# A change to a kernel

A Trainium2 kernel in raw Bass for eight cores. Each change is traced through the code before it is run; then its result is given, and at the end why.

## The inputs

From the reference program:

~~~python
kernel_name = 'mk_recurrent_d1_jaxref_1024_415e88'
~~~

The reference program's inputs, by name, type and shape, before any split over the cores:

~~~text
L0_attn_x: float32 [8, 4096, 1024]
L0_attn_W_qkv: float32 [1024, 3072]
L0_attn_b_qkv: float32 [3072]
L0_attn_ln_w: float32 [1024]
L0_attn_ln_b: float32 [1024]
L0_ffn_wqkv: float32 [2, 1024, 1536]
L0_ffn_q_scale: float32 [2, 64]
L0_ffn_k_scale: float32 [2, 64]
L0_ffn_wo: float32 [2, 512, 1024]
L0_ffn_ln_g: float32 [2, 1024]
L0_ffn_ln_b: float32 [2, 1024]
L0_ffn_w1: float32 [2, 1024, 5460]
L0_ffn_b1: float32 [2, 5460]
L0_ffn_w2: float32 [2, 2730, 1024]
L0_ffn_b2: float32 [2, 1024]
~~~

## The kernel

This version passes the check below. Parts that the changes do not touch are left out, as marked.

~~~python
import numpy as np
import ml_dtypes
import concourse.bass as bass
import concourse.mybir as mybir
from concourse.bass_utils import run_bass_kernel_spmd
from contextlib import ExitStack
F32 = mybir.dt.float32
BF16 = mybir.dt.bfloat16
AF = mybir.ActivationFunctionType
ALU = mybir.AluOpType
AX = mybir.AxisListType
NT = 4096
D = 1024
NKC = 8
WIN = 512
NW = NT // WIN
HEADS = 8
DH = 64
HID = 2730
PAIRS = 22
NTC = 8
NSTEP = 2 * NW
BF = ml_dtypes.bfloat16
# ... lines 24 to 96 left out
NCOLS = 48 + 4 * PAIRS
# ... lines 98 to 108 left out
UNIT_AT = {0: 0, 1: 1, 3: 2, 4: 3, 6: 4, 7: 5, 9: 6, 10: 7, 12: 8, 13: 9, 15: 10, 16: 11}
ADD_AT = {1: 0, 2: 1, 4: 2, 5: 3, 7: 4, 8: 5, 10: 6, 11: 7}
RS_AT = {5: 0, 11: 1}
MUL_AT = {6: 0, 7: 1, 8: 2, 9: 3, 12: 4, 13: 5, 14: 6, 15: 7}
TR_AT = {8: 0, 9: 1, 10: 2, 11: 3, 14: 4, 15: 5, 17: 6, 18: 7}
LN_ORDER = (0, 5, 1, 2, 6, 3, 7, 4)
LN_DVE = (0, 1, 2, 3, 4)
LN_POOL = (5, 6, 7)
def chunks_of(n):
    return CH4 if n % NW == 0 else CH5
def nch(n):
    return len(chunks_of(n))
def pv_slot(n):
    return PV_SLOT4 if n % NW == 0 else PV_SLOT5
CB = [0]
for _n in range(NSTEP):
    CB.append(CB[-1] + 4 * nch(_n))
def fill_edges(n):
    per = [80 // (4 * nch(n))] * (4 * nch(n)) if 0 <= n < NSTEP else []
    rest = [6, 16, 8, 66] if per else [176]
    e = [0]
    for x in per + rest:
        e.append(e[-1] + x)
    return e
def groups_done(n, pos):
    e = fill_edges(n)
    return [c for c in range(8) if e[pos] < 22 * (c + 1) <= e[pos + 1]]
def nbands(tc):
    return max(0, tc * 4 - 2)
def bands(tc):
    jjs = [j for j in range(tc * 4 - 2, tc * 4 + 2) if 0 <= j < 32]
    return jjs + ([30, 31] if tc == NTC - 1 else [])
def build_program():
# ... lines 142 to 144 left out
    dr["x"] = nc.dram_tensor("x", [NT, D], F32, kind="ExternalInput").ap()
    dr["out"] = nc.dram_tensor("out", [NT, D], F32, kind="ExternalOutput").ap()
# ... lines 147 to 156 left out
    ]:
        dr[nm] = nc.dram_tensor(nm, shp, dt, kind="ExternalInput").ap()
    dr["w1s"] = nc.dram_tensor("w1s", [2, PAIRS, 128, 2048], BF16, kind="Internal").ap()
    dr["w2s"] = nc.dram_tensor("w2s", [2, 8, 128, PAIRS * 128], BF16, kind="Internal").ap()
    dr["wqs"] = nc.dram_tensor("wqs", [D, 3 * D], BF16, kind="Internal").ap()
    dr["xnTd"] = nc.dram_tensor("xnTd", [NKC, 128, NT], BF16, kind="Internal").ap()
    dr["wqks"] = nc.dram_tensor("wqks", [2, 3, 128, 4096], BF16, kind="Internal").ap()
    base = -(-nc.sbuf_base // 32) * 32
    def at(name, shape, dtype, off):
        return nc.alloc_sbuf_tensor_at(name, shape, dtype, offset=base + off)
    def sem(name):
        return es.enter_context(nc.semaphore(name))
    yl = at("yl", [128, 4, NT], BF16, 0)
    yh = at("yh", [128, 4, NW, WIN + 1], BF16, 32768)
    o = 65600
    ident = at("ident", [128, 128], BF16, o)
# ... lines 173 to 182 left out
    W = [at(f"W{i}", [128, 8, 512], BF16, R2 + 8192 * i) for i in range(2)]
# ... lines 184 to 187 left out
    kT = [at(f"kT{i}", [128, 4, 512], BF16, o + 12288 + 4096 * i) for i in range(2)]
    vt = [at(f"vt{i}", [128, 4, 192], BF16, o + 20480 + 1536 * i) for i in range(8)]
    tab = at("tab", [128, 4, 4, DH], F32, o + 32768)
    o += 36864
# ... lines 192 to 218 left out
    PS = ps2.enter_context(nc.psum_tensor("ps", [128, 8, 512], F32))
    ps2.close()
    ps3s = ExitStack()
    ps3 = [ps3s.enter_context(nc.psum_tensor(f"ps3_{i}", [128, 512], F32)) for i in range(7)]
    ps_tb3 = ps3s.enter_context(nc.psum_tensor("ps_tb3", [128, 1024], BF16))
    ps3s.close()
    p3o = [p2]
    def sb3(name, shape, dtype):
        t = at(name, shape, dtype, p3o[0])
        n = 4 if dtype == F32 else 2
        for d in shape[1:]:
            n *= d
        p3o[0] += -(-n // 32) * 32
        return t
# ... lines 233 to 248 left out
    t_half = sb3("p3th", [128, 512], BF16)
    tmp3 = sb3("p3tmp", [128, 512], BF16)
    g_sb = sb3("p3g", [128, 1024], BF16)
    sg_sb = sb3("p3sg", [128, 1024], BF16)
    out_sb = [sb3(f"p3out{i}", [128, D], F32) for i in range(2)]
    osq = [sb3(f"osq{i}", [128, 1], F32) for i in range(2)]
    orow = {nm: sb3(f"p3o{nm}", [128, 1], F32)
            for nm in ("s1", "s1b", "mean", "m2", "var")}
    assert base + p3o[0] <= nc.sbuf_usable_end
    d_const, ini, d_spill, d_l1, d_wqs = [
        sem(n) for n in ("d_const", "ini", "d_spill", "d_l1", "d_wqs")]
    d_cq = sem("d_cq")
    d_c1 = [sem(f"d_c1{i}") for i in range(6)]
    d_c2 = [sem(f"d_c2{i}") for i in range(2)]
    d_wo = sem("d_wo")
    d_x = [sem(f"d_x{i}") for i in range(8)]
    p1_sq, p1_s1, p1_var, p1_ex, p1_nb, p1_xn, p1_tr, p1_ev = [
        sem(n) for n in ("p1_sq", "p1_s1", "p1_var", "p1_ex", "p1_nb", "p1_xn", "p1_tr", "p1_ev")]
    d_W = [sem(f"d_W{i}") for i in range(2)]
    d_tab = sem("d_tab")
    d_w1 = [sem(f"d_w1{i}") for i in range(4)]
    d_w2 = [sem(f"d_w2{i}") for i in range(2)]
    (pe_a, pe_t, pe_w1, pe_s, pe_pv, pe_wo, pe_st, pe_w2) = [sem(n) for n in (
        "pe_a", "pe_t", "pe_w1", "pe_s", "pe_pv", "pe_wo", "pe_st", "pe_w2")]
    (a_sq, a_cp, a_v, a_rs, a_ge, a_ex, a_dn, a_ysq, a_ln, a_h2) = [sem(n) for n in (
        "a_sq", "a_cp", "a_v", "a_rs", "a_ge", "a_ex", "a_dn", "a_ysq", "a_ln", "a_h2")]
    (v_ss, v_mx, v_ra, v_qn, v_tr, v_ff, v_mk, v_o, v_y, v_yc, v_ln, v_e, v_f, v_c0) = [
        sem(n) for n in ("v_ss", "v_mx", "v_ra", "v_qn", "v_tr", "v_ff", "v_mk", "v_o", "v_y",
                         "v_yc", "v_ln", "v_e", "v_f", "v_c0")]
    (p_tab, p_t1, p_t2, p_e, p_f) = [sem(n) for n in ("p_tab", "p_t1", "p_t2", "p_e", "p_f")]
    d_row3 = sem("d_row3")
    d_xn3 = [sem(f"d_xn3{i}") for i in range(2)]
    d_x2 = [sem(f"d_x2{i}") for i in range(4)]
    d_ws = [sem(f"d_ws{i}") for i in range(8)]
    d_v3 = [sem(f"d_v3{i}") for i in range(3)]
    d_out = [sem(f"d_out{i}") for i in range(2)]
    (pe_q3, a_q3, pe_v3, v_v3, pe_bs, v_sT, pe_o3, a_os, ln_o, v_th, p_m3, p_a3,
     pe_tb, a_si, v_sg, v_out) = [sem(n) for n in (
         "pe_q3", "a_q3", "pe_v3", "v_v3", "pe_bs", "v_sT", "pe_o3", "a_os", "ln_o",
         "v_th", "p_m3", "p_a3", "pe_tb", "a_si", "v_sg", "v_out")]
    CONSTS = [(ident, "ident_bf"), (ones_m, "ones_mean"), (mask_pf, "mask_pf"),
              (eps, "eps_col"), (cols, "cols"), (qk_sc, "qk_sc")]
    NCONST = 16 * len(CONSTS)
    def flat(t):
        a = t[:]
        if len(a.shape) == 2:
            return a
        if len(a.shape) == 3:
            return a.rearrange("p a b -> p (a b)")
        return a.rearrange("p a b c -> p (a b c)")
    def ycur(kc, w, t0, n):
        if kc < 4:
            return yl[:, kc, w * WIN + t0:w * WIN + t0 + n]
        return yh[:, kc - 4, w, 1 + t0:1 + t0 + n]
    def hv(kc, w, t0, n):
        if kc < 4:
            return yl[:, kc, w * WIN + t0:w * WIN + t0 + n]
        return yh[:, kc - 4, w, t0:t0 + n]
    def ntok(kc, t0, n):
        return ycur(kc, t0 // WIN, t0 % WIN, n)
    def lg_c(l, kc):
        return cols[:, LG0 + l * 8 + kc:LG0 + l * 8 + kc + 1]
    def lb_c(l, kc):
        return cols[:, LB0 + l * 8 + kc:LB0 + l * 8 + kc + 1]
    def b2_c(l, c):
        return cols[:, B20 + l * 8 + c:B20 + l * 8 + c + 1]
    def b1_c(l, ga, k):
        i = B10 + (l * 2 + ga) * PAIRS + k
        return cols[:, i:i + 1]
    def sp_W(sp, n, r):
        if n < NW:
            sp.wait_ge(d_cq, 48)
        else:
            sp.wait_ge(d_l1, 16 * 11)
        if r < 2:
            if n:
                sp.wait_ge(pe_pv, CB[n])
        else:
            sp.wait_ge(pe_a, n * 12 + 4)
        sp.dma_start(out=flat(W[r % 2]), in_=dr["wqks"][n // NW, r]).then_inc(d_W[r % 2], 16)
    def sp_tab(sp, n):
        if n:
            sp.wait_ge(p_t2, n * 16)
        sp.dma_start(out=flat(tab), in_=dr["tabs"][n % NW]).then_inc(d_tab, 16)
    def sp_w1(sp, s, k):
        K = s * PAIRS + k
        if s == 0:
            sp.wait_ge(d_c1[k // 4], 16)
        if K >= 4:
            sp.wait_ge(pe_w1, 2 * (K - 3))
        sp.dma_start(out=flat(w1sl[K % 4]), in_=dr["w1s"][s // NW, k]).then_inc(d_w1[K % 4], 16)
    def sp_w2(sp, s, c):
        C = s * 8 + c
        if s == 0:
            sp.wait_ge(d_c2[c // 4], 16)
        if C >= 2:
            sp.wait_ge(pe_w2, C - 1)
        sp.dma_start(out=flat(w2sl[C % 2]), in_=dr["w2s"][s // NW, c]).then_inc(d_w2[C % 2], 16)
    def sp_prog(sp):
        for it in range(32):
            if it >= 8:
                sp.wait_ge(p1_xn, it - 7)
            sp.dma_start(out=x_sb[it % 8][:], in_=dr["x"][it * 128:(it + 1) * 128, :]
                         ).then_inc(d_x[it % 8], 16)
        sp_W(sp, 0, 0)
        sp_W(sp, 0, 1)
        sp_tab(sp, 0)
        sp.wait_ge(p1_ev, 32)
        for kc in range(4):
            sp.dma_start(out=dr["xnTd"][kc], in_=yl[:, kc, :]).then_inc(d_spill, 16)
            sp.dma_start(out=dr["xnTd"][4 + kc].rearrange("p (w t) -> p w t", w=NW),
                         in_=yh[:, kc, :, 1:WIN + 1]).then_inc(d_spill, 16)
        for s in range(-1, NSTEP):
            n = s + 1
            if n < NSTEP:
                if s >= 0:
                    for k in range(4, 10):
                        sp_w1(sp, s, k)
                sp_W(sp, n, 2)
                if n == NW:
                    sp.wait_ge(d_l1, 16 * 11)
            if s >= 0:
                for k in range(10 if n < NSTEP else 4, PAIRS):
                    sp_w1(sp, s, k)
                for c in range(2):
                    sp_w2(sp, s, c)
            if n < NSTEP:
                for k in range(4):
                    sp_w1(sp, n, k)
            if s >= 0:
                for c in range(2, 6):
                    sp_w2(sp, s, c)
            if n + 1 < NSTEP:
                sp_tab(sp, n + 1)
                sp_W(sp, n + 1, 0)
                sp_W(sp, n + 1, 1)
            if s >= 0:
                for c in range(6, 8):
                    sp_w2(sp, s, c)
        sp.wait_ge(v_yc, 128)
        sp.wait_ge(d_wqs, 128)
        sp.wait_ge(d_row3, 80)
        for kc in range(1, NKC, 2):
            sp.dma_start(out=xnT2[0][kc][:], in_=dr["xnTd"][kc, :, 0:512]
                         ).then_inc(d_xn3[0], 16)
        for tc in range(NTC):
            for g in range(4):
                for kc in range(NKC):
                    n = tc * 32 + g * 8 + kc
                    if n >= 8:
                        sp.wait_ge(pe_q3, n - 7)
                    sp.dma_start(out=wslab[kc][:],
                                 in_=dr["wqs"][kc * 128:(kc + 1) * 128, g * 512:(g + 1) * 512]
                                 ).then_inc(d_ws[kc], 16)
            for n in range(tc * 16, tc * 16 + 16):
                if n >= 3:
                    sp.wait_ge(pe_v3, n - 2)
                kc = n % 8
                sp.dma_start(out=vslab[n % 3][:],
                             in_=dr["wqs"][kc * 128:(kc + 1) * 128, 2048:3072]
                             ).then_inc(d_v3[n % 3], 16)
            if tc + 1 < NTC:
                if tc >= 1:
                    sp.wait_ge(pe_v3, tc * 16)
                for kc in range(1, NKC, 2):
                    sp.dma_start(out=xnT2[(tc + 1) % 2][kc][:],
                                 in_=dr["xnTd"][kc, :, (tc + 1) * 512:(tc + 2) * 512]
                                 ).then_inc(d_xn3[(tc + 1) % 2], 16)
            for it in bands(tc):
                sp.wait_ge(v_out, it + 1)
                sp.dma_start(out=dr["out"][it * 128:(it + 1) * 128, :], in_=out_sb[it % 2][:]
                             ).then_inc(d_out[it % 2], 16)
        sp.wait_ge(d_out[0], 16 * 16)
        sp.wait_ge(d_out[1], 16 * 16)
    def pool_wo(pl, l):
        if l:
            pl.wait_ge(pe_wo, 64)
        pl.dma_start(out=flat(wo_sb), in_=dr["wo"][l]).then_inc(d_wo, 16)
    def pool_cast(pl, i):
        if i < 3:
            pl.dma_start(out=dr["wqks"][1, i], in_=dr["wqkv"][1, i]).then_inc(d_l1, 16)
        elif i < 9:
            a, b = (i - 3) * 4, min(PAIRS, (i - 2) * 4)
            pl.dma_start(out=dr["w1s"][1, a:b].rearrange("k p f -> (k p) f"),
                         in_=dr["w1"][1, a:b].rearrange("k p f -> (k p) f")).then_inc(d_l1, 16)
        elif i < 11:
            a = (i - 9) * 4
            pl.dma_start(out=dr["w2s"][1, a:a + 4].rearrange("k p f -> (k p) f"),
                         in_=dr["w2"][1, a:a + 4].rearrange("k p f -> (k p) f")
                         ).then_inc(d_l1, 16)
        else:
            kc = i - 11
            pl.dma_start(out=dr["wqs"][kc * 128:(kc + 1) * 128, :],
                         in_=dr["W_qkv"][kc * 128:(kc + 1) * 128, :]).then_inc(d_wqs, 16)
    def pool_prog(pl):
        for t, nm in CONSTS:
            pl.dma_start(out=flat(t), in_=dr[nm]).then_inc(d_const, 16)
        for r in range(3):
            pl.dma_start(out=dr["wqks"][0, r], in_=dr["wqkv"][0, r]).then_inc(d_cq, 16)
        pool_wo(pl, 0)
        for g in range(6):
            a, b = g * 4, min(PAIRS, g * 4 + 4)
            pl.dma_start(out=dr["w1s"][0, a:b].rearrange("k p f -> (k p) f"),
                         in_=dr["w1"][0, a:b].rearrange("k p f -> (k p) f")
                         ).then_inc(d_c1[g], 16)
        for g in range(2):
            pl.dma_start(out=dr["w2s"][0, 4 * g:4 * g + 4].rearrange("k p f -> (k p) f"),
                         in_=dr["w2"][0, 4 * g:4 * g + 4].rearrange("k p f -> (k p) f")
                         ).then_inc(d_c2[g], 16)
        for i in range(8):
            pl.memset(vt[i][:, :, 64:128], 1.0).then_inc(ini, 1)
        pl.memset(yh[:, :, 0, 0:1], 0.0).then_inc(ini, 1)
        pl.wait_ge(d_const, NCONST)
        for s in range(-1, NSTEP):
            n = s + 1
            if n >= NSTEP:
                break
            l = n // NW
            if n == NW:
                pool_wo(pl, 1)
            if 1 <= n <= 10:
                pool_cast(pl, 2 * n - 2)
                if 2 * n - 1 < 19:
                    pool_cast(pl, 2 * n - 1)
            pl.wait_ge(d_tab, 16 * (n + 1))
            for i in range(4):
                pl.tensor_tensor(out=tab[:, i], in0=tab[:, i],
                                 in1=qk_sc[:, l, i, :].unsqueeze(1).to_broadcast([128, 4, DH]),
                                 op=ALU.mult).then_inc(p_tab, 1)
            pl.wait_ge(p_tab, 4 * n + 4)
            for i in range(8):
                I = n * 8 + i
                q4 = qc[i % 2][:].rearrange("p (h t c) -> p h t c", t=2, c=32)
                t4 = t2[:].rearrange("p (h t c) -> p h t c", t=2, c=32)
                ta = tab[:, 2 * (i // 4), i % 4, :]
                tb = tab[:, 2 * (i // 4) + 1, i % 4, :]
                pl.wait_ge(a_cp, I + 1)
                if I:
                    pl.wait_ge(v_ra, I)
                pl.tensor_tensor(out=t1[:].rearrange("p (h d) -> p h d", d=DH),
                                 in0=qc[i % 2][:].rearrange("p (h d) -> p h d", d=DH),
                                 in1=ta.unsqueeze(1).to_broadcast([128, 8, DH]),
                                 op=ALU.mult).then_inc(p_t1, 1)
                for t in range(2):
                    pl.tensor_tensor(out=t4[:, :, t, :], in0=q4[:, :, 1 - t, :],
                                     in1=tb[:, 32 * t:32 * t + 32].unsqueeze(1)
                                     .to_broadcast([128, 8, 32]),
                                     op=ALU.mult).then_inc(p_t2, 1)
            for j, kc in enumerate(LN_POOL):
                J = n * 3 + j
                e = efp[j % 2]
                if j == 0:
                    pl.wait_ge(v_ln, 2 * n + 2)
                if j >= 2:
                    pl.wait_ge(a_h2, n * 8 + LN_ORDER.index(LN_POOL[j - 2]) + 1)
                pl.tensor_tensor(out=e[:], in0=hv(kc, n % NW, 0, 512), in1=rs[:],
                                 op=ALU.mult).then_inc(p_e, 1)
                pl.wait_ge(p_e, J + 1)
                pl.tensor_tensor(out=e[:], in0=e[:], in1=nb[:], op=ALU.subtract
                                 ).then_inc(p_f, 1)
        pl.wait_ge(v_yc, 128)
        for t, nm in [(lnw_bc, "lnw_bc"), (lnb_bc, "lnb_bc"), (bv_bc, "bqv_bc"),
                      (mask_band, "mask_band"), (bqkv_cols, "bqkv_cols")]:
            pl.dma_start(out=t[:], in_=dr[nm]).then_inc(d_row3, 16)
        pl.wait_ge(d_row3, 80)
        for it in range(32):
            for half in range(2):
                n = it * 2 + half
                hs = slice(half * 512, (half + 1) * 512)
                pl.wait_ge(v_th, n + 1)
                if n:
                    pl.wait_ge(p_a3, n)
                pl.tensor_mul(out=tmp3[:], in0=t_half[:], in1=lnw_bc[:, hs]).then_inc(p_m3, 1)
                pl.wait_ge(p_m3, n + 1)
                if it >= 2:
                    pl.wait_ge(v_sg, it - 1)
                pl.tensor_add(out=s_nat[it % 2][:, hs], in0=tmp3[:], in1=lnb_bc[:, hs]
                              ).then_inc(p_a3, 1)
    def pe_pair(pe, s, k):
        K = s * PAIRS + k
        pe.wait_ge(d_w1[K % 4], 16 * (K // 4 + 1))
        if k < 2:
            if s:
                pe.wait_ge(v_yc, s * 8 - 1 if k == 0 else s * 8)
        else:
            pe.wait_ge(v_ff, K - 1)
        for ga in range(2):
            if k == 0 and ga == 1 and s:
                pe.wait_ge(v_yc, s * 8)
            for j, kc in enumerate(LN_ORDER):
                if k == 0 and ga == 0:
                    pe.wait_ge(a_h2, s * 8 + j + 1)
                mm = pe.matmul(out=PS[:, 2 * (k % 2) + ga, :],
                               lhsT=w1sl[K % 4][:, kc, ga * 128:(ga + 1) * 128],
                               rhs=h2n[:, kc, :], start=(j == 0), stop=(j == 7))
            mm.then_inc(pe_w1, 1)
    def pe_unit(pe, n, u):
        r, tt = divmod(u, 4)
        w = n % NW
        if tt == 0:
            pe.wait_ge(d_W[r % 2], 16 * (2 * n + 1 + (r == 2)) if r % 2 == 0 else 16 * (n + 1))
        if u == 0:
            pe.wait_ge(a_h2, n * 8)
        elif u >= 3:
            q = u - 3
            if q < 8:
                pe.wait_ge(a_cp, n * 8 + q + 1)
            else:
                pe.wait_ge(a_v, n * 4 + q - 7)
        for kc in range(NKC):
            mm = pe.matmul(out=PS[:, 4 + u % 3, :], lhsT=hv(kc, w, tt * 128, 128),
                           rhs=W[r % 2][:, kc, :], start=(kc == 0), stop=(kc == NKC - 1))
        mm.then_inc(pe_a, 1)
    def pe_tr(pe, n, i):
        I = n * 8 + i
        pe.wait_ge(v_qn, I + 1)
        if i:
            pe.wait_ge(v_tr, I)
        for p in range(4):
            mm = pe.matmul(out=PS[:, 7, p * 128:(p + 1) * 128],
                           lhsT=qn[i % 2][:, p * 128:(p + 1) * 128], rhs=ident[:],
                           start=True, stop=True)
        mm.then_inc(pe_t, 1)
    def pe_chunk(pe, n, j):
        p, ci = divmod(j, nch(n))
        b = 4 + 2 * (j % 2)
        if j == 0:
            pe.wait_ge(v_tr, n * 8 + 8)
            pe.wait_ge(a_v, n * 4 + 4)
        if j >= 2:
            pe.wait_ge(a_ex, CB[n] + j - 1)
        for jt, a, e in chunks_of(n)[ci][0]:
            src = kT[(n + 1 + jt // 4) % 2]
            for hh in range(2):
                mm = pe.matmul(out=PS[:, b + hh, a:e],
                               lhsT=src[hh * 64:hh * 64 + 64, p,
                                        (jt % 4) * 128:(jt % 4) * 128 + 128],
                               rhs=qT[hh * 64:hh * 64 + 64, p, a:e], start=True, stop=True)
        mm.then_inc(pe_s, 1)
    def pe_pvp(pe, n, p, ci):
        N = nch(n)
        if ci == 0:
            if p:
                pe.wait_ge(v_o, n * 8 + 2 * p)
            else:
                pe.wait_ge(a_v, n * 4 + 4)
                if n >= 1:
                    pe.wait_ge(v_ff, (n - 1) * PAIRS + PAIRS)
        pe.wait_ge(v_mk, CB[n] + p * N + ci + 1)
        for jt, a, e in chunks_of(n)[ci][0]:
            vv = vt[((n + 1 + jt // 4) % 2) * 4 + jt % 4]
            for hh in range(2):
                mm = pe.matmul(out=PS[:, 2 + hh, a:e], lhsT=vv[:, p, 64 * hh:64 * hh + 128],
                               rhs=pT[(p % 2) * 5 + ci][:, hh, a:e], start=(jt == 4),
                               stop=(ci == N - 1 and e == 512))
        mm.then_inc(pe_pv, 1)
    def pe_fill(pe, s, a, b):
        for m in range(a, b):
            c, fk = divmod(m, PAIRS)
            C = s * 8 + c
            if fk == 0:
                pe.wait_ge(d_w2[C % 2], 16 * (C // 2 + 1))
                if c >= 2:
                    pe.wait_ge(v_yc, C - 1)
                else:
                    pe.wait_ge(v_ff, s * PAIRS + PAIRS - 1)
            if fk == PAIRS - 1 and c == 0:
                pe.wait_ge(v_ff, s * PAIRS + PAIRS)
            mm = pe.matmul(out=PS[:, c % 2, :], lhsT=w2sl[C % 2][:, fk, :], rhs=ffn[:, fk, :],
                           start=(fk == 0), stop=(fk == PAIRS - 1))
            if fk == PAIRS - 1:
                mm.then_inc(pe_w2, 1)
    def pe_wop(pe, n):
        if n % NW == 0:
            pe.wait_ge(d_wo, 16 * (n // NW + 1))
        pe.wait_ge(v_o, n * 8 + 8)
        for c in range(NKC):
            if c >= 2:
                pe.wait_ge(v_y, n * 8 + c - 1)
            for p in range(4):
                mm = pe.matmul(out=PS[:, 2 + c % 2, :], lhsT=wo_sb[:, p, c * 128:(c + 1) * 128],
                               rhs=o_asm[:, p, :], start=(p == 0), stop=(p == 3))
            mm.then_inc(pe_wo, 1)
    def pe_stats(pe, n):
        pe.wait_ge(a_ex, CB[n + 1])
        for kc in range(NKC):
            pe.wait_ge(v_y, n * 8 + kc + 1)
            pe.matmul(out=PS[:, 4, :], lhsT=ones_m[:], rhs=hv(kc, n % NW, 0, 512),
                      start=(kc == 0), stop=(kc == NKC - 1))
            pe.wait_ge(a_ysq, n * 8 + kc + 1)
            pe.matmul(out=PS[:, 5, :], lhsT=ones_m[:], rhs=ysq[kc % 2][:],
                      start=(kc == 0), stop=(kc == NKC - 1)).then_inc(pe_st, 1)
    def pe_prog(pe):
        pe.wait_ge(d_const, NCONST)
        for it in range(32):
            pe.wait_ge(p1_xn, it + 1)
            if it >= 4:
                pe.wait_ge(p1_ev, it - 3)
            for kc in range(NKC):
                mm = pe.matmul(out=PS[:, 2 * (it % 4) + kc // 4, (kc % 4) * 128:(kc % 4) * 128 + 128],
                               lhsT=xn_sb[it % 4][:, kc * 128:(kc + 1) * 128], rhs=ident[:],
                               start=True, stop=True)
            mm.then_inc(p1_tr, 1)
        pe.wait_ge(p1_ev, 32)
        pe.wait_ge(ini, 9)
        pe.wait_ge(v_c0, 1)
        for s in range(-1, NSTEP):
            n = s + 1
            for k in range(PAIRS):
                if s >= 0:
                    pe_pair(pe, s, k)
                if n < NSTEP:
# ... lines 661 to 668 left out
            N = nch(n)
# ... lines 670 to 677 left out
            J = 4 * N
# ... lines 679 to 692 left out
        for tc in range(NTC):
# ... lines 694 to 721 left out
            for jj in bands(tc):
                W = min(384, NT - jj * 128)
# ... lines 724 to 752 left out
    def act_unit(act, n, u):
        S = PS[:, 4 + u % 3, :]
        if u < 8:
            I = n * 8 + u
# ... lines 757 to 765 left out
        else:
            tt = u - 8
            act.wait_ge(pe_a, n * 12 + u + 1)
            if n >= 1:
                act.wait_ge(pe_pv, CB[n])
            dst = vt[(n % 2) * 4 + tt][:].rearrange("p g (b d) -> p g b d", d=DH)
            act.activation(out=dst[:, :, 0::2, :],
                           in_=S.rearrange("p (g b d) -> p g b d", b=2, d=DH),
                           func=AF.Copy).then_inc(a_v, 1)
    def act_rs(act, n, b):
        B = 2 * n + b
        act.wait_ge(v_mx, B + 1)
        act.activation(out=ss[:, b], in_=ss[:, b], func=AF.Ln).then_inc(a_rs, 1)
        act.wait_ge(a_rs, 2 * B + 1)
        act.activation(out=ss[:, b], in_=ss[:, b], func=AF.Exp, scale=-0.5).then_inc(a_rs, 1)
    def act_pair(act, s, k):
        K = s * PAIRS + k
        act.wait_ge(pe_w1, 2 * K + 1)
        if K >= 2:
            act.wait_ge(v_ff, K - 1)
        act.activation(out=gel[k % 2][:], in_=PS[:, 2 * (k % 2), :], func=AF.Gelu,
                       bias=b1_c(s // NW, 0, k)).then_inc(a_ge, 1)
    def act_chunk(act, n, j):
        p, ci = divmod(j, nch(n))
        N = nch(n)
        a, e = chunks_of(n)[ci][1]
        b = 4 + 2 * (j % 2)
        act.wait_ge(pe_s, CB[n] + j + 1)
        if p >= 2:
            act.wait_ge(pe_pv, CB[n] + (p - 2) * N + ci + 1)
        if j == 0:
            act.wait_ge(pe_a, n * 12 + 12)
        act.activation(out=pT[(p % 2) * 5 + ci][:, :, a:e], in_=PS[:, b:b + 2, a:e], func=AF.Exp,
                       bias=negm[:, n // NW:n // NW + 1], scale=8.0).then_inc(a_ex, 1)
    def act_den(act, n, p):
        D0 = n * 12 + 3 * p
        act.wait_ge(pe_pv, CB[n] + (p + 1) * nch(n))
        if p:
            act.wait_ge(v_o, n * 8 + 2 * p)
        else:
            act.wait_ge(pe_t, n * 8 + 8)
        act.activation(out=rl[0:64, :], in_=PS[64:128, 2, :], func=AF.Ln).then_inc(a_dn, 1)
        act.activation(out=rl[64:128, :], in_=PS[0:64, 3, :], func=AF.Ln).then_inc(a_dn, 1)
        act.wait_ge(a_dn, D0 + 2)
        act.activation(out=rl[:], in_=rl[:], func=AF.Exp, scale=-1.0).then_inc(a_dn, 1)
# ... lines 811 to 837 left out
    def act_prog(act):
        act.wait_ge(d_const, NCONST)
        act.wait_ge(ini, 12)
        act.mul(out=negm[:], in_=negm[:], mul=-8.0).then_inc(ini, 1)
        for g in range(9):
            if g < 8:
                for it in range(4 * g, 4 * g + 4):
                    act.wait_ge(d_x[it % 8], 16 * (it // 8 + 1))
                    if it:
                        act.wait_ge(p1_sq, it)
# ... lines 848 to 857 left out
            if g < 8:
# ... lines 859 to 863 left out
                act.activation(out=st["var"][:, gs], in_=st["var"][:, gs], func=AF.Exp,
                               scale=-0.5).then_inc(p1_ex, 1)
        act.wait_ge(ini, 13)
        for s in range(-1, NSTEP):
            n = s + 1
# ... lines 869 to 878 left out
            N = nch(n)
# ... lines 880 to 935 left out
    def dve_slot(dve, s, n, k):
        if s >= 0:
            K = s * PAIRS + k
# ... lines 939 to 947 left out
        if k in UNIT_AT and UNIT_AT[k] < 8:
            i = UNIT_AT[k]
            I = n * 8 + i
# ... lines 951 to 956 left out
        if k in ADD_AT:
            i = ADD_AT[k]
            I = n * 8 + i
# ... lines 960 to 968 left out
        if k in MUL_AT:
            i = MUL_AT[k]
            I = n * 8 + i
# ... lines 972 to 980 left out
        if k in TR_AT:
            i = TR_AT[k]
            I = n * 8 + i
# ... lines 984 to 990 left out
    def dve_mask(dve, n, j):
        p, ci = divmod(j, nch(n))
        (m0, m1), (c0, c1) = chunks_of(n)[ci][2:4]
        t = pT[(p % 2) * 5 + ci]
        dve.wait_ge(a_ex, CB[n] + j + 1)
        dve.scalar_tensor_tensor(out=t[:, :, m0:m1], in0=t[:, :, m0:m1], scalar=3.0e38,
                                 in1=mask_pf[:, c0:c1].unsqueeze(1).to_broadcast([128, 2, c1 - c0]),
                                 op0=ALU.min, op1=ALU.mult).then_inc(v_mk, 1)
    def dve_o(dve, n, p):
        dve.wait_ge(a_dn, n * 12 + 3 * p + 3)
        if p == 0:
            dve.wait_ge(pe_t, n * 8 + 8)
        for hh in range(2):
            ph = slice(64 * hh, 64 * hh + 64)
            dve.tensor_tensor(out=o_asm[ph, p, :], in0=PS[ph, 2 + hh, :], in1=rl[ph, :],
                              op=ALU.mult).then_inc(v_o, 1)
    def dve_yc(dve, s, c):
        l, w = divmod(s, NW)
        C = s * 8 + c
        dve.wait_ge(pe_w2, C + 1)
        y = ycur(c, w, 0, 512)
        dve.scalar_tensor_tensor(out=y, in0=PS[:, c % 2, :], scalar=b2_c(l, c), in1=y,
                                 op0=ALU.add, op1=ALU.add).then_inc(v_yc, 1)
    def dve_col0(dve, w):
        dve.tensor_copy(out=yh[:, :, w + 1, 0:1], in_=yh[:, :, w, WIN:WIN + 1]).then_inc(v_c0, 1)
    def dve_lnk(dve, n, i):
        kc = LN_DVE[i]
        J = n * 5 + i
        if i >= 2:
            dve.wait_ge(a_h2, n * 8 + LN_ORDER.index(LN_DVE[i - 2]) + 1)
        dve.tensor_tensor(out=efd[i % 2][:], in0=hv(kc, n % NW, 0, 512), in1=rs[:], op=ALU.mult
                          ).then_inc(v_e, 1)
        dve.wait_ge(v_e, J + 1)
        dve.tensor_tensor(out=efd[i % 2][:], in0=efd[i % 2][:], in1=nb[:], op=ALU.subtract
                          ).then_inc(v_f, 1)
    def dve_prog(dve):
# ... lines 1027 to 1031 left out
        dve.wait_ge(p1_s1, 4)
        dve.wait_ge(ini, 9)
        for l in range(2):
            dve.tensor_mul(out=negm[:, l:l + 1], in0=mx[:, 2 * l:2 * l + 1],
                           in1=mx[:, 2 * l + 1:2 * l + 2]).then_inc(ini, 1)
        dve.memset(st["nb"][:], 0.0).then_inc(ini, 1)
        for g in range(9):
            if g < 8:
                for it in range(4 * g, 4 * g + 4):
                    dve.wait_ge(d_x[it % 8], 16 * (it // 8 + 1))
                    dve.reduce_sum(out=st["s1"][:, it:it + 1], in_=x_sb[it % 8][:], axis=AX.X
                                   ).then_inc(p1_s1, 1)
# ... lines 1044 to 1055 left out
            if g >= 1:
                for it in range(4 * g - 4, 4 * g):
                    dve.wait_ge(p1_tr, it + 1)
                    w, t0 = it // 4, (it % 4) * 128
                    for hl in range(2):
                        src = PS[:, 2 * (it % 4) + hl, :].rearrange("p (g t) -> p g t", t=128)
                        dst = (yl[:, :, it * 128:it * 128 + 128] if hl == 0
                               else yh[:, :, w, 1 + t0:1 + t0 + 128])
                        ev = dve.tensor_copy(out=dst, in_=src)
                    ev.then_inc(p1_ev, 1)
            if g < 8:
                dve.wait_ge(p1_ex, 2 * g + 2)
                dve.wait_ge(ini, 12)
                dve.tensor_mul(out=st["nb"][:, gs], in0=st["nm"][:, gs], in1=st["var"][:, gs]
                               ).then_inc(p1_nb, 1)
        dve.wait_ge(p1_ev, 32)
        dve.tensor_copy(out=yh[:, :, 1:NW, 0:1], in_=yh[:, :, 0:NW - 1, WIN:WIN + 1]
                        ).then_inc(v_c0, 1)
        dve.wait_ge(v_c0, 1)
        c0 = 1
        for s in range(-1, NSTEP):
# ... lines 1077 to 1087 left out
            N = nch(n)
# ... lines 1089 to 1097 left out
            J = 4 * N
# ... lines 1099 to 1139 left out
        for tc in range(NTC):
# ... lines 1141 to 1150 left out
            for it in bands(tc):
                W = min(384, NT - it * 128)
# ... lines 1153 to 1201 left out
_CACHE = {}
def _get_program():
    if "nc" not in _CACHE:
        _CACHE["nc"] = build_program()
    return _CACHE["nc"]
# ... lines 1207 to 1224 left out
~~~

## The check

Each version is built for the chip and then run in the instruction-level simulator with its race detector on. The run must end, and the outputs must be finite and agree with the reference within bounds. A version can fail by a data race, a semaphore race, a deadlock, NaN or inf, wrong values, a read of memory that it has not written, or a refusal by the build. The simulator fills memory that was never written with NaN and refuses most reads of bytes that still belong to an earlier tile.

## Change 1, to the kernel above

~~~diff
--- before.py
+++ after.py
@@ -446,6 +446,7 @@
         for r in range(3):
             pl.dma_start(out=dr["wqks"][0, r], in_=dr["wqkv"][0, r]).then_inc(d_cq, 16)
         pool_wo(pl, 0)
+        pl.wait_ge(d_x[7], 64)
         for g in range(6):
             a, b = g * 4, min(PAIRS, g * 4 + 4)
             pl.dma_start(out=dr["w1s"][0, a:b].rearrange("k p f -> (k p) f"),
~~~

### Trace

1. The diff has one hunk, in `pool_prog`. It adds `pl.wait_ge(d_x[7], 64)` after `pool_wo(pl, 0)` and before the six `d_c1` cast DMAs. It touches only semaphore `d_x[7]` and the Pool queue. No buffer, bank, shape or index changes.

2. What raises `d_x[7]`? The only printed increments are in `sp_prog`: `for it in range(32)` with `.then_inc(d_x[it % 8], 16)`. Index 7 is met at it = 7, 15, 23 and 31, giving 16, 32, 48 and 64. The value 64 is therefore reachable in count, and it is exactly the completion of the load for it = 31. As a number the threshold is sound.

3. What must happen before the load it = 31 is issued? For it >= 8 the loop has `sp.wait_ge(p1_xn, it - 7)`. By hand:
 - it = 0..7: no wait; d_x[7] reaches 16 after it = 7.
 - it = 8: needs p1_xn >= 1.
 - it = 15: needs p1_xn >= 8; it then brings d_x[7] to 32.
 - it = 31: needs p1_xn >= 24; it then brings d_x[7] to 64.
 So Pool now waits for 24 normalised x tiles.

4. Does anything that produces those tiles depend on what Pool issues after the new line? After the wait come six DMAs into w1s, two into w2s, then `pl.memset(vt[i][:, :, 64:128], 1.0).then_inc(ini, 1)` eight times, then `pl.memset(yh[:, :, 0, 0:1], 0.0).then_inc(ini, 1)`. That is 9 increments of `ini`. Pool's program is one in-order stream, so none of these nine instructions is reached while the wait is unmet.

5. Who waits on `ini`? On DVE: `dve.wait_ge(p1_s1, 4)`, then `dve.wait_ge(ini, 9)`. After it come two `tensor_mul` with `ini` (10, 11) and `dve.memset(st["nb"][:], 0.0).then_inc(ini, 1)` (12). The `for g in range(9)` loop follows. On ACT: `act.wait_ge(d_const, NCONST)` and `act.wait_ge(ini, 12)`, then the `mul` that makes 13, then its g loop. On PE: `pe.wait_ge(ini, 9)` comes later, after phase 1. The sum 9 + 2 + 1 = 12 agrees with ACT's threshold and 13 with its later `act.wait_ge(ini, 13)`, so Pool's nine are all needed.

6. Who increments `p1_xn`? The increment is in left-out lines: lines 848 to 857 and 859 to 863 of ACT's loop, or 1044 to 1055 of DVE's loop, are the places left. SP and Pool are printed in full and do not raise it. PE's phase 1 is printed and waits on it, incrementing `p1_tr` only. Both candidate loops stand behind `ini`: ACT's behind 12, DVE's behind 9. Could the five lines 1027 to 1031 before `dve.wait_ge(ini, 9)` raise it? They precede the setup wait `p1_s1` >= 4 and the loop that sums x tiles, while a normalised tile needs `p1_ex` from ACT, whose first printed x work is behind `ini` 12. PE's wait `p1_xn >= it + 1` ties the count to one tile each, so 24 increments cannot come from there.

7. Could `ini` reach 9 without Pool? The other increments printed are DVE's three and ACT's one, all behind the waits for 9 and 12. The cycle is then: Pool waits d_x[7] = 64; SP stops at it = 8 waiting p1_xn >= 1; the producer of p1_xn waits for ini; ini stays short because Pool's memsets sit behind the wait. `d_x[7]` rests at 16. Nothing in the schedule's timing opens this, since each link is a program-order link.

8. Other places, briefly. The constants and `d_cq`, `d_wo` DMAs are issued before the new line, so `d_const` still reaches `NCONST` and ACT and PE pass that wait. PE then stops at `p1_xn` >= 1. On the data side, the added wait removes no ordering and moves no access, so no new race opens; `d_x[7]` has increments from one DMA at a time on its slot, each reload being held by `p1_xn`.

9. Weighing: the circular wait is met on every schedule, at the eighth reuse of the x buffers, before any other fault could be reached. The unseen increment of `p1_xn` is the one gap, and the printed waits confine it to loops behind `ini`. The forecast is that the run stops with SP, Pool, ACT, DVE and PE all waiting.

Verdict before the run: it deadlocks (chance of passing: 2 in 100).

### Result

The version deadlocked.

~~~text
DeadlockException: Deadlock detected!
simulate(): machine quiescent with 5 timeline(s) still parked — deadlock:
  Core 0: ACT waits for PL, PL waits for SP, SP waits for ACT.
  Core 0: ACT is stuck at I-19694 (EventSemaphore, just before kernel.py:842): ini (Sem101) is 0 and must be >= 12. PL I-30625 (Memset, kernel.py:460) would add 1, but comes 9 instructions after I-30616, where PL is stuck; 12 more instructions would add to it.
  Core 0: PL is stuck at I-30616 (EventSemaphore, just before kernel.py:452): d_x7 (Sem122) is 16 and must be >= 64. SP I-31978 (DMACopy, kernel.py:351) would add 16, but comes 15 instructions after I-31963, where SP is stuck; 2 more instructions would add to it.
  Core 0: SP is stuck at I-31963 (EventSemaphore, just before kernel.py:351): p1_xn (Sem128) is 0 and must be >= 1. ACT I-19724 (Activation, kernel.py:856) would add 1, but comes 30 instructions after I-19694, where ACT is stuck; 31 more instructions would add to it.
  Core 0: PE is stuck at I-214 (EventSemaphore, just before kernel.py:649): p1_xn (Sem128) is 0 and must be >= 1. ACT I-19724 (Activation, kernel.py:856) would add 1, but comes 30 instructions after I-19694, where ACT is stuck; 31 more instructions would add to it.
  Core 0: DVE is stuck at I-24949 (EventSemaphore, just before kernel.py:1036): ini (Sem101) is 0 and must be >= 9. PL I-30625 (Memset, kernel.py:460) would add 1, but comes 9 instructions after I-30616, where PL is stuck; 12 more instructions would add to it.
~~~

## Trying a fix

Step 7 found this cycle. Pool's `d_x7` rests at 16 of 64, SP lacks `p1_xn` 1, and ACT and DVE lack `ini` 12 and 9. Pool's nine setup memsets must precede the new wait, which can still hold back the eight casts.

~~~diff
--- before.py
+++ after.py
@@ -447,4 +447,7 @@
             pl.dma_start(out=dr["wqks"][0, r], in_=dr["wqkv"][0, r]).then_inc(d_cq, 16)
         pool_wo(pl, 0)
+        for i in range(8):
+            pl.memset(vt[i][:, :, 64:128], 1.0).then_inc(ini, 1)
+        pl.memset(yh[:, :, 0, 0:1], 0.0).then_inc(ini, 1)
         pl.wait_ge(d_x[7], 64)
         for g in range(6):
@@ -457,7 +460,4 @@
                          in_=dr["w2"][0, 4 * g:4 * g + 4].rearrange("k p f -> (k p) f")
                          ).then_inc(d_c2[g], 16)
-        for i in range(8):
-            pl.memset(vt[i][:, :, 64:128], 1.0).then_inc(ini, 1)
-        pl.memset(yh[:, :, 0, 0:1], 0.0).then_inc(ini, 1)
         pl.wait_ge(d_const, NCONST)
         for s in range(-1, NSTEP):
~~~

The nine `ini` increments no longer depend on the x loads, so ACT and DVE can start and raise `p1_xn`, and SP can bring `d_x[7]` to 64. SP waits on `d_c1` and `d_c2` only after all x loads, so no new cycle is seen. The memsets had no wait before them originally, so moving them earlier should expose no race. Left-out uses of these buffers or of `d_x[7]` are the small remaining risk. Chance of passing: 96 in 100.

The patched version passed the check.

The run confirms that the cycle is gone and that no race or second fault shows in the simulator; the patched version was not run on a chip. The patch cures the fault. The eight casts into `w1s` and `w2s` still follow `pl.wait_ge(d_x[7], 64)`. Only the nine memsets are no longer held back. The worry about left-out uses of these buffers or of `d_x[7]` did not come true.

## Why change 1 failed

The deciding rule comes from the code: a wait cannot be met when its increments depend on later instructions of the stream it blocks. Before the change nothing on Pool ahead of the memsets waited for a semaphore, so phase 1 could always start. A chip would hang too: the Trainium skill's page on debugging hangs names an unsatisfiable set of semaphore waits as a cause. That was not run on a chip.

The trace in hindsight. The forecast was right. Steps 4 to 7 decided it, and the patched version passed with only the place of the nine memsets changed.

Step 9 is false in "at the eighth reuse of the x buffers": it = 8 is the first reuse, of `x_sb[0]`.

Step 6 rested on left-out lines for the producer of `p1_xn`; the result settles that doubt, since the message places the first increment on ACT, 30 instructions after the wait where ACT is stuck.

To carry over. When a semaphore wait is added to an engine's stream, list the increments that come after it on that stream and check whether the producers of the awaited count wait for any of them, directly or through other engines. Here SP, which raises `d_x[7]`, never waits for `ini`; it waits for `p1_xn`, and ACT, which raises that, waits for `ini`.
